# A change to a kernel

A Trainium2 kernel in raw Bass. Each change is traced through the code before it is run; then its result is given, and at the end why.

## The inputs

The reference program's inputs, by name, type and shape:

~~~text
x: float32 [32, 512, 256]
adj: int32 [512, 512]
L0_gnn_W1: float32 [256, 256]
L0_gnn_W2: float32 [256, 256]
L0_gnn_W3: float32 [256, 256]
L1_gnn_W: float32 [256, 256]
L1_gnn_a: float32 [128]
L2_gnn_Wq: float32 [256, 256]
L2_gnn_bq: float32 [256]
L2_gnn_Wk: float32 [256, 256]
L2_gnn_bk: float32 [256]
L2_gnn_Wv: float32 [256, 256]
L2_gnn_bv: float32 [256]
L2_gnn_Wo: float32 [256, 256]
L2_gnn_bo: float32 [256]
L2_gnn_gamma: float32 [256]
L2_gnn_beta: float32 [256]
L3_gnn_W: float32 [4, 256, 64]
L3_gnn_a: float32 [4, 128]
~~~

## The kernel

This version passes the check below. Parts that the changes do not touch are left out, as marked.

~~~python
import concourse.bass as bass
from concourse import mybir
from contextlib import ExitStack
def gnn_stack_kernel(nc, x, adj, W1, W2, W3, gat1_W, gat1_a, Wq, bq, Wk, bk, Wv, bv, Wo, bo,
# ... lines 5 to 14 stand in the diff
    NT = N // P
    KT = C // P
    H = gat3_W.shape[0]
    D = C // H
# ... lines 19 to 25 stand in the diff
    MASKED = -1e30
    LOWEST = -3e38
    QK_SCALE = float(D) ** -0.5
    ctx = ExitStack()
    with ctx:
        def sb(name, shape, dt=f32):
            return ctx.enter_context(nc.sbuf_tensor(name, shape, dt))
        ident = sb("ident", [P, P])
# ... lines 34 to 41 left out
        b_cols = sb("b_cols", [P, 3, KT])
        b_rows = sb("b_rows", [P, 3, C])
        row_any = sb("row_any", [P, NT])
        part_any = sb("part_any", [P, 1])
        all_any = sb("all_any", [1, 1])
        minus_one = sb("minus_one", [P, 1])
# ... lines 48 to 54 stand in the diff
        qT = sets("qT", [P, KT, N])
        qx = sets("qx", [P, NT, QE])
        vals = sets("vals", [P, NT, H * DV])
        pA = sets("pA", [P, NT, N])
        pB = sets("pB", [P, NT, N])
        stats = sets("stats", [P, NT, 6])
        mv = sets("mv", [P, NT, 2])
        rstd = sets("rstd", [P, NT])
        nb = sets("nb", [P, NT])
        rowmax = sets("rowmax", [P, H, NT])
        negmax = sets("negmax", [P, H, NT])
# ... lines 66 to 79 stand in the diff
        elu_b = [[qT[s][:, p, :].rearrange("p (t d) -> p t d", t=NT) for p in range(2)] for s in range(SETS)]
        gat_p = [[pA[s], pB[s]] for s in range(SETS)]
        gat_r = [[qT[s][:, 0, :], qT[s][:, 1, :], hT[s][:, 0, :], hT[s][:, 1, :]] for s in range(SETS)]
        r_dram = {g: [nc.dram_tensor(f"r_dram{g}_{s}", [H * NT, P], f32).ap() for s in range(SETS)] for g in (1, 3)}
        prob2 = [[pA[s], pB[s], pX[0], pX[1]] for s in range(SETS)]
        probT2 = [[pX[2], pA[s], pB[s], pX[2]] for s in range(SETS)]
# ... lines 86 to 91 left out
        ps = ctx.enter_context(nc.psum_tensor("ps", [P, 8, 512], f32))
        def sem(name):
            return ctx.enter_context(nc.semaphore(name))
# ... lines 95 to 101 left out
        setup_ok = sem("setup_ok")
# ... lines 103 to 105 left out
        BANK = {
            "T0": 6, "U": 2, "V0": 6, "E0": 0, "E1": 1, "E2": 4, "E3": 2, "PT0": 1, "PT1": 5, "PT2": 4,
            "PT3": 7, "A": 2, "T1": 0, "Q1.0": 4, "Q1.1": 6, "d1": 2, "bc1": 6, "RT1": 5, "G1.0": 0,
            "G1.1": 4, "G1.2": 1, "G1.3": 5, "T2": 0, "QT": 6, "KT": 0, "V2": 2, "S0.0": 6, "S0.1": 4,
            "S0.2": 6, "S0.3": 4, "S1.0": 0, "S1.1": 6, "S1.2": 0, "S1.3": 2, "PT0.0": 1, "PT0.1": 4,
            "PT0.2": 7, "PT0.3": 3, "PT1.0": 7, "PT1.1": 3, "PT1.2": 2, "PT1.3": 0, "RB0": 3,
            "G2.0": 2, "PT2.0": 4, "PT2.1": 6, "PT2.2": 5, "PT2.3": 1, "PT3.0": 7, "PT3.1": 6,
            "PT3.2": 0, "PT3.3": 5, "RB1": 1, "G2.1": 5, "WO": 2, "T3": 4, "Q3.0": 2, "Q3.1": 6,
            "d3": 6, "bc3": 6, "RT3": 4, "G3.0": 3, "G3.1": 5, "G3.2": 1, "G3.3": 7,
        }
# ... lines 116 to 122 stand in the diff
                t = self.c // SETS
                return t * per + k if self.i is None else self.i * per + (t * per + k)
        class Signal:
            def __init__(self, name, per=1):
                self.per, self.sem = per, sem(name)
            def wait(self, eng, w, k=1):
                if w is not None:
                    eng.wait_ge(self.sem, w.count(self.per, k))
            def wait_apart(self, eng, w, k=1):
                self.wait(eng, w, k)
                eng.sem_inc(waits_done, 1)
        def per_norm(name, per=1, norms=(0, 1, 2, 3, "in")):
            return {n: Signal(f"{name}_{n}", per) for n in norms}
# ... lines 136 to 146 stand in the diff
        hT_ready = per_norm("hT_ready", 1, LAYERS)
        uTp_ready = Signal("uTp_ready")
# ... lines 149 to 162 left out
        agg0_norm = Signal("agg0_norm", NT)
        x1_ready = Signal("x1_ready", 2)
# ... lines 165 to 173 stand in the diff
        gvals_ready = per_gat("gvals_ready", H)
        rT_ready = per_gat("rT_ready")
        rT_out = per_gat("rT_out")
        r_written = per_gat("r_written", 16)
        r_loaded = per_gat("r_loaded", 32)
# ... lines 179 to 196 left out
        v2_ready = Signal("v2_ready")
        s2_ready = [Signal(f"s2_ready{p}", NT) for p in range(2)]
# ... lines 199 to 211 stand in the diff
        inv_ready = Signal("inv_ready", 2)
        agg2_ready = Signal("agg2_ready", 2)
        oT_ready = Signal("oT_ready", 2)
        wop_ready = Signal("wop_ready")
        o_ready = Signal("o_ready")
# ... lines 217 to 232 stand in the diff
            return ap.rearrange("(t p) n -> p t n", p=P)
        CONST_DMAS = [
            (w3[:, :, :], rows(W3)),
            (wgat[:, 0, :, 0:C], rows(gat1_W)),
            *[(wgat[:, 1, k, 0:C].rearrange("p (h d) -> p h d", h=H),
# ... lines 238 to 250 left out
        def rows_in(bank):
            return ps[:, bank:bank + 2, :].rearrange("p b (t c) -> p (b t) c", c=C)
        def slots(eng, first, slot):
            first(Work(0))
            for n in range(1, B + 2):
                slot(*[Work(n - d) if 0 <= n - d < B else None for d in range(SETS + 1)])
# ... lines 257 to 264 stand in the diff
                s, n = w.s, w.count(1, 0)
                if w.i is not None:
                    n = sp.snap(n)
                xg_ready[3].wait(sp, w, 2)
                sp.dma_start(out_dram[n], xc[s][:, :, :]).then_inc(x_stored[s], 16)
            def load_next(w):
                x1_ready.wait(sp, w, 2)
                load(w)
            def spread(w, g):
# ... lines 274 to 276 left out
                rT_out[g].wait(sp, w)
                sp.dma_start(rows_dram, growT[s][:, :]).then_inc(r_written[g].sem, 16)
                r_written[g].wait(sp, w, 16)
# ... lines 280 to 295 stand in the diff
                sp.dma_start(w12[:, k, :, :], rows(src)).then_inc(w12_in, 16)
            sp.dma_start(adj_i[:, :, :], rows(adj)).then_inc(adj_in, 16)
            for dst, src in CONST_DMAS:
# ... lines 299 to 308 stand in the diff
        def _(pool):
            nc.gpsimd.memset(ident[:, :], 0.0).then_inc(ident_ok, 1)
            nc.gpsimd.memset(minus_half[:, :], -0.5).then_inc(ident_ok, 1)
            pool.wait_ge(ident_ok, 2)
            nc.gpsimd.affine_select(out=ident[:, :], in_=ident[:, :], compare_op=ALU.not_equal,
                                    fill=1.0, base=0, pattern=[[-1, P]],
                                    channel_multiplier=1).then_inc(ident_ok, 1)
            def deviation(w, norm):
                if w is None:
                    return
# ... lines 319 to 326 stand in the diff
                if w is None:
                    return
                s = w.s
                values = vals[s][:, :, :].rearrange("p t (h e) -> p t h e", h=H)
                gval_ready[g].wait(pool, w, 2)
                for h in range(H):
                    last = nc.gpsimd.tensor_tensor(
                        values[:, :, h, 0:D], qx[s][:, :, h * D:(h + 1) * D],
                        gval[s][:, 0, :, h:h + 1].broadcast_to([P, NT, D]), ALU.mult)
# ... lines 336 to 341 stand in the diff
                s = w.s
                elu_r[g].wait(pool, w, p + 1)
                nc.gpsimd.tensor_tensor(elu_a[s][p], elu_a[s][p], xc[s][:, :, p * 2 * D:(p + 1) * 2 * D],
                                        ALU.add).then_inc(xr_ready[g].sem, 1)
            def residual0(w, half):
                if w is None:
                    return
                s, t = w.s, slice(2 * half, 2 * half + 2)
# ... lines 350 to 356 stand in the diff
                    return
                s = w.s
                hn_ready[2].wait(pool, w, NT)
                nc.gpsimd.tensor_tensor(
                    xc[s][:, :, :], xc[s][:, :, :],
                    b_rows[:, 2, :].unsqueeze(1).broadcast_to([P, NT, C]), ALU.add).then_inc(xb_ready.sem, 1)
            def residual2(w):
# ... lines 364 to 366 left out
                xb_ready.wait(pool, w)
# ... lines 368 to 391 stand in the diff
        def _(act):
            def normalised(w, norm, t):
# ... lines 394 to 402 stand in the diff
                                     scale=rstd[s][:, t:t + 1]).then_inc(hn_ready[norm].sem, 1)
            def h_transposed(w, layer):
# ... lines 405 to 408 left out
                nc.scalar.copy(hT[w.s][:, :, :], ps[:, bank:bank + 2, :]).then_inc(hT_ready[layer].sem, 1)
            def u_out(w):
# ... lines 411 to 413 left out
                nc.scalar.copy(qT[w.s][:, :, :], ps[:, BANK["U"]:BANK["U"] + 2, :]).then_inc(uT_ready.sem, 1)
            def v_out(w, layer):
# ... lines 416 to 418 left out
                nc.scalar.copy(vals[w.s][:, :, 0:C], rows_in(BANK[f"V{layer}"])).then_inc(
# ... lines 420 to 429 left out
            def weights_out0(w, t):
                if w is None:
                    return
                pT0p_ready.wait(act, w, t + 1)
                nc.scalar.copy(pB[w.s][:, t, :], ps[:, BANK[f"PT{t}"], :]).then_inc(pT0_act.sem, 1)
# ... lines 435 to 443 left out
            def q_out(w, g, half):
# ... lines 445 to 448 left out
                nc.scalar.copy(qx[w.s][:, 2 * half:2 * half + 2, :], ps[:, bank:bank + 2, 0:QE]).then_inc(
                    qx_ready[g].sem, 1)
            def gat_row_exp(w, g):
# ... lines 452 to 454 left out
                gexp_ready[g].wait(act, w, 3)
# ... lines 456 to 465 left out
            def elu_relu(w, g, p):
                if w is None:
                    return
                s = w.s
                z = hn[s][:, :, p * 2 * D:(p + 1) * 2 * D]
                gnorm[g].wait(act, w, 2 * p + 2)
                nc.scalar.activation(elu_a[s][p], z, ACT.Relu).then_inc(elu_r[g].sem, 1)
# ... lines 473 to 479 left out
            def elu_exp(w, g, p):
                if w is None:
                    return
                s = w.s
                elu_m[g].wait(act, w, p + 1)
                nc.scalar.activation(elu_b[s][p], elu_b[s][p], ACT.Exp, scale=-1.0).then_inc(elu_e[g].sem, 1)
# ... lines 486 to 494 left out
            def exp2(w, h, t):
                if w is None:
                    return
                s, row = w.s, prob2[w.s][h][:, t, :]
                if t == 0:
                    shift2.wait(act, w, h // 2 + 1)
                nc.scalar.activation(row, row, ACT.Exp, bias=negmax[s][:, h, t:t + 1], scale=QK_SCALE,
                                     accum_out=rowsum[s][:, h, t:t + 1]).then_inc(p2_ready[h].sem, 1)
            def weights_out2(w, h, t):
                if w is None:
# ... lines 505 to 520 stand in the diff
                rinv2.wait(act, w, p + 1)
                nc.scalar.copy(kT[w.s][:, p, :].rearrange("p (t h d) -> p t h d", t=NT, h=2),
                               rinv[w.s][:, 2 * p:2 * p + 2, :].rearrange("p h t -> p t h").unsqueeze(3)
                               .broadcast_to([P, NT, 2, D])).then_inc(invc_ready.sem, 1)
            def inverse_out(w, p):
# ... lines 526 to 528 left out
                nc.scalar.copy(kT[w.s][:, p, :], ps[:, BANK[f"RB{p}"], :]).then_inc(inv_ready.sem, 1)
            def slot(a, b, c, d):
# ... lines 531 to 539 left out
                exp0(a, 3); weights_out0(a, 2); normalised(b, 2, 3); gat_row_exp(c, 3); gat_exp(c, 3)
                h_transposed(b, 2); relu0(a, 0); relu0(a, 1); relu0(a, 2); relu0(a, 3)
                biased_out(b, "QT", 0); biased_out(b, "QT", 1); biased_out(b, "KT", 0)
                biased_out(b, "KT", 1); normalised(a, 1, 0); normalised(a, 1, 1); normalised(a, 1, 2)
# ... lines 544 to 552 stand in the diff
                nc.scalar.activation(act_probe[:, :], minus_half[:, 0:1], ACT.Exp)
                normalised(a, 0, 0); normalised(a, 0, 1); normalised(a, 0, 2); normalised(a, 0, 3)
                h_transposed(a, 0); u_out(a); exp0(a, 0); exp0(a, 1); weights_out0(a, 0); v_out(a, 0)
                exp0(a, 2); exp0(a, 3); weights_out0(a, 2); relu0(a, 0); relu0(a, 1); relu0(a, 2)
# ... lines 557 to 559 left out
                act.wait_ge(setup_ok, SETUP)
            slots(act, first, slot)
        @block.vector
        def _(dve):
            def statistics(w, norm):
# ... lines 565 to 573 stand in the diff
                    {1: x1_ready, 2: xg_ready[1], 3: x2_ready}[norm].wait(dve, w, 1 if norm == 3 else 2)
                for t in range(NT):
                    last = nc.vector.bn_stats(stats[s][:, t, :], src[:, t, :])
                last.then_inc(stats_ok[norm].sem, 1)
            def mean_and_variance(w, norm):
# ... lines 579 to 581 left out
                stats_ok[norm].wait_apart(dve, w, 1)
                for t in range(NT):
                    last = nc.vector.bn_aggr(mv[s][:, t, :], stats[s][:, t, :])
                last.then_inc(mv_ready[norm].sem, 1)
            def shift_of_norm(w, norm):
# ... lines 587 to 593 stand in the diff
            def masked_max0(w, t):
# ... lines 595 to 602 left out
            def lrelu0(w, t):
                if w is None:
                    return
                row = pA[w.s][:, t, :]
                masked0.wait(dve, w, t + 1)
                nc.vector.scalar_tensor_tensor(out=row, in0=row, scalar=SLOPE, in1=row,
                                               op0=ALU.mult, op1=ALU.max).then_inc(lrelu_ready.sem, 1)
# ... lines 610 to 620 left out
            def weights_out0(w, t):
                if w is None:
                    return
                pT0p_ready.wait(dve, w, t + 1)
                nc.vector.tensor_copy(pB[w.s][:, t, :], ps[:, BANK[f"PT{t}"], :]).then_inc(pT0_dve.sem, 1)
# ... lines 626 to 630 left out
            def gat_max_t(w, g):
                if w is None:
                    return
                s = w.s
# ... lines 635 to 651 stand in the diff
                                        ALU.subtract).then_inc(gexp_ready[g].sem, 1)
                gexp_ready[g].wait(dve, w, 1)
                nc.vector.tensor_scalar(gexp[s][:, 1, :, :], gexp[s][:, 1, :, :], -(1 - SLOPE), 0.0,
                                        ALU.mult, ALU.min).then_inc(gexp_ready[g].sem, 1)
            def gat_rows_out(w, g):
                if w is None:
                    return
                rT_ready[g].wait(dve, w)
                nc.vector.tensor_copy(growT[w.s][:, :], ps[0:H * NT, BANK[f"RT{g}"], 0:P]).then_inc(rT_out[g].sem, 1)
            def gat_weights(w, g, h, *ts):
# ... lines 662 to 680 left out
            def gat_norm(w, g, h):
                if w is None:
                    return
                s = w.s
                agg = ps[:, BANK[f"G{g}.{h}"], 0:NT * DV].rearrange("p (t e) -> p t e", t=NT)
                gagg_ready[g].wait(dve, w, h + 1)
                nc.vector.reciprocal(rinv[s][:, h, :], agg[:, :, D]).then_inc(grinv[g].sem, 1)
                grinv[g].wait(dve, w, h + 1)
                nc.vector.tensor_tensor(
                    hn[s][:, :, h * D:(h + 1) * D], agg[:, :, 0:D],
                    rinv[s][:, h, :].unsqueeze(2).broadcast_to([P, NT, D]), ALU.mult).then_inc(gnorm[g].sem, 1)
            def gat_out(w, g, p):
# ... lines 693 to 697 left out
                nc.vector.scalar_tensor_tensor(
                    out=xc[s][:, :, p * 2 * D:(p + 1) * 2 * D], in0=elu_b[s][p], scalar=minus_one[:, 0:1],
                    in1=elu_a[s][p], op0=ALU.add, op1=ALU.add).then_inc(xg_ready[g].sem, 1)
            def masked_max2(w, p, t, hh):
                if w is None:
                    return
                s, h = w.s, 2 * p + hh
                if hh == 0:
                    s2_ready[p].wait_apart(dve, w, t + 1)
                nc.vector.tensor_tensor_reduce(
                    out=prob2[s][h][:, t, :], in0=ps[:, BANK[f"S{p}.{t}"] + hh, :], in1=mask_nz[:, t, :],
                    scale=1.0, scalar=LOWEST, op0=ALU.add, op1=ALU.max,
                    accum_out=rowmax[s][:, h, t:t + 1]).then_inc(masked2[p].sem, 1)
            def softmax_shift2(w, p):
# ... lines 712 to 714 left out
                masked2[p].wait(dve, w, 2 * NT)
                nc.vector.tensor_scalar(negmax[s][:, hs, :], rowmax[s][:, hs, :],
                                        -QK_SCALE, None, ALU.mult).then_inc(shift2.sem, 1)
            def weights_out2(w, h, t):
                if w is None:
# ... lines 720 to 742 stand in the diff
                s = w.s
                p2_ready[2 * p].wait(dve, w, NT)
                p2_ready[2 * p + 1].wait(dve, w, NT)
                hs = slice(2 * p, 2 * p + 2)
                nc.vector.reciprocal(rinv[s][:, hs, :], rowsum[s][:, hs, :]).then_inc(rinv2.sem, 1)
# ... lines 748 to 754 left out
            def o_out(w):
# ... lines 756 to 758 left out
                nc.vector.tensor_tensor(hn[w.s][:, :, :], rows_in(BANK["WO"]),
                                        b_rows[:, 0, :].unsqueeze(1).broadcast_to([P, NT, C]),
                                        ALU.add).then_inc(o_ready.sem, 1)
# ... lines 762 to 768 left out
            def slot(a, b, c, d):
                statistics(a, 0); inverse_sums2(c, 1); weights_out2(c, 2, 3); weights_out2(c, 3, 0)
                weights_out2(c, 3, 2); mean_and_variance(a, 0); gat_weights(b, 1, 0, 0, 1, 2, 3)
                norm2(c, 0); gat_weights(b, 1, 1, 0); shift_of_norm(a, 0); norm2(c, 1)
                gat_weights(b, 1, 1, 1, 2, 3); gat_weights(b, 1, 2, 0, 1, 2); o_out(c); statistics(c, "in")
                mean_and_variance(c, "in"); gat_weights(b, 1, 2, 3); gat_norm(b, 1, 0)
                gat_weights(b, 1, 3, 0); shift_of_norm(c, "in"); gat_weights(b, 1, 3, 1, 2, 3)
                gat_norm(b, 1, 1); times_gamma(c); gat_norm(b, 1, 2); statistics(c, 3); masked_max0(a, 0)
# ... lines 777 to 783 stand in the diff
                masked_max2(b, 1, 0, 1); gat_weights(c, 3, 0, 1, 2); masked_max2(b, 0, 1, 0)
                masked_max2(b, 0, 1, 1); masked_max2(b, 0, 2, 0); masked_max2(b, 0, 2, 1)
# ... lines 786 to 797 stand in the diff
                nc.vector.tensor_copy(w12T[:, :, :, :].rearrange("p a k c -> p (a k) c"),
                                      ps[:, 0:4, 0:C]).then_inc(setup_ok, 1)
# ... lines 800 to 804 left out
            def product_out():
                dve.wait_ge(setup_pe, 2)
                nc.vector.tensor_copy(wA[:, :, :], ps[:, 4:6, 0:C]).then_inc(setup_ok, 1)
                dve.wait_ge(masks_ok, 2)
            def gat_vectors(g, side):
                dve.wait_ge(bias_in, BIASES)
                dve.wait_ge(consts_in, CONSTS)
                for k in range(KT):
# ... lines 813 to 820 left out
                    nc.vector.reduce_sum(wgat[:, g, k, C + side * H:C + (side + 1) * H],
                                         wa_tmp[:, side, k, :, :], AX.X).then_inc(wa_ok, 1)
            def neighbours():
# ... lines 824 to 826 left out
                nc.vector.reduce_max(row_any[:, :], mask_nz[:, :, :], AX.X).then_inc(poison_ok, 1)
                dve.wait_ge(poison_ok, 1)
                nc.vector.tensor_reduce(part_any[:, :], row_any[:, :], AX.X, ALU.min).then_inc(poison_ok, 1)
            def adjacency_out():
                dve.wait_ge(setup_pe, 3)
                nc.vector.tensor_copy(adjT[:, :, :], ps[:, 0:4, :]).then_inc(setup_ok, 1)
            def bias_out():
                dve.wait_ge(setup_pe, 4)
                nc.vector.tensor_tensor(b_rows[:, 0, :], ps[:, 4, 0:C], b_rows[:, 0, :],
                                        ALU.add).then_inc(setup_ok, 1)
            def least_neighbours():
                dve.wait_ge(setup_pe, 5)
                nc.vector.tensor_reduce(all_any[:, :], ps[0:1, 5, 0:P], AX.X, ALU.min).then_inc(setup_ok, 1)
            def second_vectors(w):
                if w is None or w.c != 1:
                    return
                gat_vectors(1, 0)
                gat_vectors(1, 1)
            def poison():
# ... lines 846 to 849 left out
                nc.vector.tensor_scalar(minus_one[:, :], minus_one[:, :], -1.0, None,
                                        ALU.add).then_inc(setup_ok, 1)
            def first(a):
                statistics(a, 0); mean_and_variance(a, 0); shift_of_norm(a, 0); factors_out(); masks()
                product_out(); masked_max0(a, 0); masked_max0(a, 1); masked_max0(a, 2); lrelu0(a, 0)
                masked_max0(a, 3); softmax_shift0(a); lrelu0(a, 1); lrelu0(a, 2); lrelu0(a, 3)
# ... lines 856 to 862 stand in the diff
        def _(pe):
            def transposed(w, layer, t):
                if w is None:
                    return
                s, bank = w.s, BANK[f"T{layer}"]
                hn_ready[layer].wait(pe, w, t + 1)
                for k in range(KT):
                    last = nc.tensor.transpose(ps[:, bank + k, t * P:(t + 1) * P],
                                               hn[s][:, t, k * P:(k + 1) * P], ident[:, :])
                if t == NT - 1:
                    last.then_inc(hTp_ready[layer].sem, 1)
# ... lines 874 to 914 left out
            def weights_transposed0(w, t):
                if w is None:
                    return
                p0_ready.wait(pe, w, t + 1)
                for j in range(NT):
                    last = nc.tensor.transpose(ps[:, BANK[f"PT{t}"], j * P:(j + 1) * P],
                                               pA[w.s][:, t, j * P:(j + 1) * P], ident[:, :])
                last.then_inc(pT0p_ready.sem, 1)
            def aggregate0(w, t):
                if w is None:
                    return
                s = w.s
                if t == 0:
                    v0_ready.wait(pe, w)
                (pT0_act if t % 2 == 0 else pT0_dve).wait(pe, w, t // 2 + 1)
                for j in range(NT):
                    last = nc.tensor.matmul(rows_in(BANK["A"])[:, t, :], pB[s][:, t, j * P:(j + 1) * P],
                                            vals[s][:, j, 0:C], start=(j == 0), stop=(j == NT - 1))
                if t == NT - 1:
                    last.then_inc(agg0_ready.sem, 1)
            def q_rows(w, g, t):
# ... lines 936 to 938 left out
                    hT_ready[g].wait(pe, w)
# ... lines 940 to 956 stand in the diff
                grow_ready[g].wait(pe, w)
                nc.tensor.transpose(ps[0:H * NT, BANK[f"RT{g}"], 0:P], grow[w.s][:, :, :].rearrange("p h t -> p (h t)"),
                                    ident[:, :]).then_inc(rT_ready[g].sem, 1)
# ... lines 960 to 966 left out
            def gat_aggregate(w, g, h):
# ... lines 968 to 1003 left out
            def weights_transposed2(w, h, t):
                if w is None:
                    return
                p2_ready[h].wait(pe, w, t + 1)
                for j in range(NT):
                    last = nc.tensor.transpose(ps[:, BANK[f"PT{h}.{t}"], j * P:(j + 1) * P],
                                               prob2[w.s][h][:, t, j * P:(j + 1) * P], ident[:, :])
                last.then_inc(pT2p_ready[h].sem, 1)
# ... lines 1012 to 1019 left out
            def aggregate2(w, p):
# ... lines 1021 to 1025 left out
                for h in (2 * p, 2 * p + 1):
                    pT2_act[h].wait(pe, w, 2)
                    pT2_dve[h].wait(pe, w, 2)
# ... lines 1029 to 1045 left out
            def slot(a, b, c, d):
# ... lines 1047 to 1049 left out
                gnorm[3].wait(pe, d, 4); weights_transposed2(c, 3, 0); weights_transposed2(c, 2, 2)
                weights_transposed2(c, 2, 3); weights_transposed2(c, 3, 1); weights_transposed2(c, 3, 2)
                pT2_act[2].wait(pe, c, 2); weights_transposed2(c, 3, 3); inverse_spread(c, 0)
                pT2_dve[2].wait(pe, c, 2); inverse_spread(c, 1); aggregate2(c, 1); gat_aggregate(b, 1, 0)
# ... lines 1054 to 1068 left out
                weights_transposed0(a, 0)
                if a is None:
# ... lines 1071 to 1078 stand in the diff
                agg0_norm.wait(pe, a, 4); v_rows(b, 2, 0); scores2(b, 0, 0); scores2(b, 1, 0)
                rT_out[3].wait(pe, c); scores2(b, 0, 1)
                masked2[0].wait(pe, b, 2); scores2(b, 0, 2); v_rows(b, 2, 1)
                masked2[1].wait(pe, b, 2); transposed(a, 1, 0); v_rows(b, 2, 2); transposed(a, 1, 1)
                v_rows(b, 2, 3); transposed(a, 1, 2)
                masked2[0].wait(pe, b, 4); scores2(b, 0, 3)
                masked2[0].wait(pe, b, 6); scores2(b, 1, 1); transposed(a, 1, 3)
# ... lines 1086 to 1088 left out
                gat_aggregate(c, 3, 0)
                masked2[0].wait(pe, b, 8); q_rows(a, 1, 0); scores2(b, 1, 2)
                gnorm[3].wait(pe, c, 1); scores2(b, 1, 3); q_rows(a, 1, 1)
                masked2[1].wait(pe, b, 4); q_rows(a, 1, 2)
                masked2[1].wait(pe, b, 6); weights_transposed2(b, 0, 0); q_rows(a, 1, 3)
# ... lines 1094 to 1104 stand in the diff
                pT2_act[0].wait(pe, b, 2)
                if a is None and b is None:
                    idle_turns(BANK["G3.3"], 9)
                gat_aggregate(c, 3, 3)
# ... lines 1109 to 1117 left out
            def product():
                pe.wait_ge(setup_ok, 1)
# ... lines 1120 to 1124 left out
                pe.wait_ge(setup_ok, 2)
# ... lines 1126 to 1138 left out
            def poison():
                pe.wait_ge(poison_ok, 2)
                nc.tensor.transpose(ps[0:1, 5, 0:P], part_any[:, 0:1], ident[:, :]).then_inc(setup_pe, 1)
                pe.wait_ge(setup_ok, 4)
                nc.tensor.transpose(ps[:, 5, 0:1], all_any[0:1, 0:1].broadcast_to([1, P]),
                                    ident[0:1, 0:1]).then_inc(setup_pe, 1)
            def first(a):
# ... lines 1146 to 1149 left out
                weights_transposed0(a, 0); weights_transposed0(a, 1); v0_ready.wait(pe, a); aggregate0(a, 0)
                weights_transposed0(a, 2); weights_transposed0(a, 3); aggregate0(a, 1); aggregate0(a, 2)
                pT0_dve.wait(pe, a, 2); aggregate0(a, 3); agg0_norm.wait(pe, a, 4); masked0.wait(pe, a, 1)
                pT0_act.wait(pe, a, 1); pT0_dve.wait(pe, a, 1); pT0_act.wait(pe, a, 2); adjacency()
                bias_row(); poison(); agg0_norm.wait(pe, a, 4); idle_turns(6, 23); pe.wait_ge(setup_ok, 6)
# ... lines 1155 to 1162 stand in the diff
        "L2_gnn_bq", "L2_gnn_Wk", "L2_gnn_bk", "L2_gnn_Wv", "L2_gnn_bv", "L2_gnn_Wo", "L2_gnn_bo",
        "L2_gnn_gamma", "L2_gnn_beta", "L3_gnn_W", "L3_gnn_a"]
# ... lines 1165 to 1179 left out
~~~

## The check

Each version is built for the chip and then run in the instruction-level simulator with its race detector on. The run must end, and the outputs must be finite and agree with the reference within bounds. A version can fail by a data race, a semaphore race, a deadlock, NaN or inf, wrong values, a read of memory that it has not written, or a refusal by the build. The simulator fills memory that was never written with NaN and refuses most reads of bytes that still belong to an earlier tile.

## Change 1, to the kernel above

~~~diff
--- before.py
+++ after.py
@@ -5,10 +5,10 @@
                      gamma, beta, gat3_W, gat3_a, out):
     f32 = mybir.dt.float32
     i32 = mybir.dt.int32
-    u16 = mybir.dt.uint16
     ALU = mybir.AluOpType
     ACT = mybir.ActivationFunctionType
     AX = mybir.AxisListType
+    REDUCE = bass.bass_isa.ReduceOp
     P = 128
     HALF = P // 2
     B, N, C = x.shape
@@ -19,7 +19,6 @@
     QE = C + 2 * H
     DV = D + 1
     SETS = 3
-    X_SETS = 2
     ROUNDS = (B - 2) // SETS
     EPS = 1e-5
     SLOPE = 0.2
@@ -48,7 +47,7 @@
         act_probe = sb("act_probe", [P, 1])
         def sets(name, shape):
             return [sb(f"{name}{s}", shape) for s in range(SETS)]
-        x_in = [sb(f"x_in{s}", [P, NT, C]) for s in range(X_SETS)]
+        x_in = sets("x_in", [P, NT, C])
         xc = sets("xc", [P, NT, C])
         hn = sets("hn", [P, NT, C])
         hT = sets("hT", [P, KT, N])
@@ -66,14 +65,12 @@
         rowsum = sets("rowsum", [P, H, NT])
         rinv = sets("rinv", [P, H, NT])
         dm = sets("dm", [P, H])
-        dmax = sets("dmax", [H, 1])
+        dtop = sets("dtop", [P, H])
         gexp = sets("gexp", [P, 2, NT, H])
         gval = sets("gval", [P, 2, NT, H])
         grow = sets("grow", [P, H, NT])
         growT = sets("growT", [H * NT, P])
         pX = [sb(f"pX{n}", [P, NT, N]) for n in range(3)]
-        SPLIT = ((1, 0), (1, 1))
-        halves = {ht: sb(f"halves{ht[0]}_{ht[1]}", [P, 2, N], u16) for ht in SPLIT}
         kT = [qx[s][:, :, :].rearrange("p t c -> p (t c)")[:, 0:KT * N].rearrange("p (k n) -> p k n", k=KT)
               for s in range(SETS)]
         elu_a = [[qx[s][:, :, p * 2 * D:(p + 1) * 2 * D] for p in range(2)] for s in range(SETS)]
@@ -116,7 +113,7 @@
         SETUP = 6
         class Work:
             def __init__(self, c, i=None):
-                self.c, self.i, self.s, self.x = c, i, c % SETS, c % X_SETS
+                self.c, self.i, self.s = c, i, c % SETS
             def count(self, per, k):
                 return self.c * per + k if self.i is None else self.i * (SETS * per) + (self.c * per + k)
             def turn(self, per, k):
@@ -136,11 +133,12 @@
         def per_gat(name, per=1):
             return {g: Signal(f"{name}_{g}", per) for g in (1, 3)}
         LAYERS = (0, 1, 2, 3)
-        x_loaded = [sem(f"x_loaded{s}") for s in range(X_SETS)]
+        x_loaded = [sem(f"x_loaded{s}") for s in range(SETS)]
         x_stored = [sem(f"x_stored{s}") for s in range(SETS)]
         stats_ok = per_norm("stats_ok")
         mv_ready = per_norm("mv_ready")
-        rstd_ready = per_norm("rstd_ready", 2)
+        var_eps = per_norm("var_eps")
+        rstd_ready = per_norm("rstd_ready")
         nb_ready = per_norm("nb_ready")
         hn_ready = per_norm("hn_ready", NT)
         hTp_ready = per_norm("hTp_ready", 1, LAYERS)
@@ -165,9 +163,7 @@
         qp_ready = per_gat("qp_ready", 2)
         qx_ready = per_gat("qx_ready", 2)
         dm_ready = per_gat("dm_ready")
-        dT_ready = per_gat("dT_ready")
-        dmax_ready = per_gat("dmax_ready")
-        dmax_bc = per_gat("dmax_bc")
+        dtop_ready = per_gat("dtop_ready")
         gexp_ready = per_gat("gexp_ready", 3)
         grow_ready = per_gat("grow_ready")
         gval_ready = per_gat("gval_ready", 2)
@@ -199,13 +195,9 @@
         masked2 = [Signal(f"masked2_{p}", 2 * NT) for p in range(2)]
         shift2 = Signal("shift2", 2)
         p2_ready = [Signal(f"p2_ready{h}", NT) for h in range(H)]
-        pT2p_ready = [Signal(f"pT2p_ready{h}", NT - sum(g == h for g, _ in SPLIT)) for h in range(H)]
-        def turns(h, t):
-            return sum((h, u) not in SPLIT for u in range(t + 1))
+        pT2p_ready = [Signal(f"pT2p_ready{h}", NT) for h in range(H)]
         pT2_act = [Signal(f"pT2_act{h}", NT // 2) for h in range(H)]
         pT2_dve = [Signal(f"pT2_dve{h}", NT // 2) for h in range(H)]
-        halves_ready = {ht: Signal(f"halves_ready{ht[0]}_{ht[1]}") for ht in SPLIT}
-        halvesT_in = {ht: Signal(f"halvesT_in{ht[0]}_{ht[1]}", 16) for ht in SPLIT}
         rinv2 = Signal("rinv2", 2)
         invc_ready = Signal("invc_ready", 2)
         invp_ready = Signal("invp_ready", 2)
@@ -217,16 +209,6 @@
         xb_ready = Signal("xb_ready")
         og_ready = Signal("og_ready")
         x2_ready = Signal("x2_ready")
-        def words(w, h, t):
-            return prob2[w.s][h][:, t, :].bitcast(u16)
-        def split_of(w, h, t):
-            return words(w, h, t).rearrange("p (n q) -> p q n", q=2)
-        def turned(w, h, t):
-            return words(w, h, t).rearrange("p (b n) -> p b n", n=P)
-        def turned_flat(w, h, t):
-            return words(w, h, t).rearrange("p (q n) -> p q n", q=2)
-        def joined(w, h, t):
-            return probT2[w.s][h][:, t, :].bitcast(u16).rearrange("p (n q) -> p q n", q=2)
         x_dram = x.rearrange("b (t p) c -> b p t c", p=P)
         out_dram = out.rearrange("b (t p) c -> b p t c", p=P)
         def rows(ap):
@@ -257,8 +239,11 @@
         block = ctx.enter_context(nc.Block())
         @block.sync
         def _(sp):
-            def load(w, ahead=X_SETS):
-                sp.dma_start(x_in[w.x][:, :, :], x_dram[w.c + ahead]).then_inc(x_loaded[w.x], 16)
+            def load(w, ahead=SETS):
+                s, n = w.s, w.count(1, ahead)
+                if w.i is not None:
+                    n = sp.snap(n)
+                sp.dma_start(x_in[s][:, :, :], x_dram[n]).then_inc(x_loaded[s], 16)
             def store(w):
                 if w is None:
                     return
@@ -280,16 +265,9 @@
                 for dst, first in ((qT[s], 0), (hT[s], 2)):
                     src = rows_dram.rearrange("(o h t) p -> o h (t p)", o=1, h=H)[:, first:first + 2, :]
                     sp.dma_start(dst[:, :, :], src.broadcast_to([P, 2, N])).then_inc(r_loaded[g].sem, 16)
-            def turn_halves(w, h, t):
-                if w is None:
-                    return
-                halves_ready[h, t].wait(sp, w)
-                sp.dma_start_transpose(turned(w, h, t), halves[h, t][:, :, :].rearrange("p q n -> p (q n)")).then_inc(
-                    halvesT_in[h, t].sem, 16)
             def slot(a, b, c, more=True):
                 if more:
                     load_next(a)
-                turn_halves(b, 1, 0); turn_halves(b, 1, 1)
                 spread(a, 1); store(c); spread(b, 3)
             load(Work(0), 0)
             for k, src in enumerate((W1, W2)):
@@ -299,10 +277,10 @@
                 sp.dma_start(dst, src).then_inc(consts_in, 16)
             for s in range(SETS):
                 sp.sem_inc(x_stored[s], 16)
-                if 0 < s < X_SETS:
+                if s > 0:
                     load(Work(s), 0)
             for n in range(B + 2):
-                slot(*[Work(n - d) if 0 <= n - d < B else None for d in range(SETS)], more=n + X_SETS < B)
+                slot(*[Work(n - d) if 0 <= n - d < B else None for d in range(SETS)], more=n + SETS < B)
             for s in range(SETS):
                 sp.wait_ge(x_stored[s], 16 * (1 + len(range(s, B, SETS))))
         @block.gpsimd
@@ -319,8 +297,8 @@
                 s = w.s
                 mv_ready[norm].wait_apart(pool, w, 1)
                 nc.gpsimd.tensor_scalar(rstd[s][:, :], mv[s][:, :, 1], EPS, None,
-                                        ALU.add).then_inc(rstd_ready[norm].sem, 1)
-                rstd_ready[norm].wait(pool, w, 1)
+                                        ALU.add).then_inc(var_eps[norm].sem, 1)
+                var_eps[norm].wait(pool, w)
                 nc.gpsimd.tensor_tensor(rstd[s][:, :], rstd[s][:, :], minus_half[:, :],
                                         ALU.pow).then_inc(rstd_ready[norm].sem, 1)
             def gat_values(w, g):
@@ -336,6 +314,12 @@
                     if h == 0:
                         last = nc.gpsimd.tensor_copy(values[:, :, :, D], gval[s][:, 0, :, :])
                     last.then_inc(gvals_ready[g].sem, 1)
+            def gat_top(w, g):
+                if w is None:
+                    return
+                dm_ready[g].wait(pool, w)
+                nc.gpsimd.partition_all_reduce(dtop[w.s][:, :], dm[w.s][:, :], P, REDUCE.max).then_inc(
+                    dtop_ready[g].sem, 1)
             def gat_residual(w, g, p):
                 if w is None:
                     return
@@ -350,7 +334,7 @@
                 if half == 0:
                     pool.wait_ge(x_stored[s], w.turn(16, 16))
                 agg0_norm.wait(pool, w, 2 * half + 2)
-                nc.gpsimd.tensor_tensor(xc[s][:, t, :], x_in[w.x][:, t, :], hn[s][:, t, :],
+                nc.gpsimd.tensor_tensor(xc[s][:, t, :], x_in[s][:, t, :], hn[s][:, t, :],
                                         ALU.add).then_inc(x1_ready.sem, 1)
             def plus_beta(w):
                 if w is None:
@@ -368,24 +352,17 @@
                 og_ready.wait(pool, w)
                 nc.gpsimd.tensor_tensor(xc[s][:, :, :], xc[s][:, :, :], hn[s][:, :, :],
                                         ALU.add).then_inc(x2_ready.sem, 1)
-            def split_halves(w, h, t):
-                if w is None:
-                    return
-                p2_ready[h].wait(pool, w, t + 1)
-                if w.c:
-                    halvesT_in[h, t].wait(pool, Work(w.c - 1), 16)
-                nc.gpsimd.tensor_copy(halves[h, t][:, :, :], split_of(w, h, t)).then_inc(halves_ready[h, t].sem, 1)
             def slot(a, b, c, d):
                 gat_values(b, 1); deviation(a, 0); deviation(c, "in"); residual2(c); gat_residual(b, 1, 0)
-                deviation(c, 3); gat_residual(b, 1, 1); deviation(b, 2); plus_beta(b); residual0(a, 0)
-                residual0(a, 1); gat_values(c, 3); deviation(a, 1)
-                split_halves(b, 1, 1); gat_residual(c, 3, 0); gat_residual(c, 3, 1)
+                deviation(c, 3); gat_residual(b, 1, 1); deviation(b, 2); plus_beta(b); gat_top(c, 3)
+                residual0(a, 0); residual0(a, 1); gat_values(c, 3); deviation(a, 1); gat_top(a, 1); gat_residual(c, 3, 0)
+                gat_residual(c, 3, 1)
             def load_biases():
                 for dst, src in BIAS_DMAS:
                     pool.dma_start(dst, src, allow_slow_non_contiguous=True).then_inc(bias_in, 16)
             def first(a):
                 pool.wait_ge(ident_ok, 3)
-                deviation(a, 0); load_biases(); residual0(a, 0); residual0(a, 1); deviation(a, 1)
+                deviation(a, 0); load_biases(); residual0(a, 0); residual0(a, 1); deviation(a, 1); gat_top(a, 1)
                 pool.wait_ge(bias_in, BIASES)
             slots(pool, first, slot)
         @block.scalar
@@ -394,9 +371,9 @@
                 if w is None:
                     return
                 s = w.s
-                src = x_in[w.x] if norm == 0 else hn[s] if norm == "in" else xc[s]
+                src = {0: x_in, "in": hn}.get(norm, xc)[s]
                 if t == 0:
-                    rstd_ready[norm].wait(act, w, 2)
+                    rstd_ready[norm].wait(act, w)
                     nb_ready[norm].wait(act, w)
                 nc.scalar.activation(hn[s][:, t, :], src[:, t, :], ACT.Identity if norm == "in" else ACT.Relu,
                                      bias=nb[s][:, t:t + 1],
@@ -505,16 +482,8 @@
                     return
                 if h == 3 and t == 1:
                     agg2_ready.wait(act, w, 1)
-                if h == 2 and t == 0:
-                    pT2_dve[1].wait(act, w, 1)
-                pT2p_ready[h].wait(act, w, turns(h, t))
+                pT2p_ready[h].wait(act, w, t + 1)
                 nc.scalar.copy(probT2[w.s][h][:, t, :], ps[:, BANK[f"PT{h}.{t}"], :]).then_inc(pT2_act[h].sem, 1)
-            def join_halves(w, h, t):
-                if w is None:
-                    return
-                halvesT_in[h, t].wait(act, w, 16)
-                pT2p_ready[0].wait(act, w, t + 1)
-                nc.scalar.copy(joined(w, h, t), turned_flat(w, h, t)).then_inc(pT2_act[h].sem, 1)
             def inverse_columns(w, p):
                 if w is None:
                     return
@@ -544,9 +513,9 @@
                 normalised(a, 1, 3); v_out(b, 2); h_transposed(a, 1); exp2(b, 1, 0); exp2(b, 1, 1)
                 exp2(b, 1, 2); exp2(b, 0, 0); exp2(b, 0, 1); q_out(a, 1, 0); weights_out2(b, 0, 0)
                 exp2(b, 1, 3); q_out(a, 1, 1); exp2(b, 0, 2); exp2(b, 0, 3); exp2(b, 2, 0); elu_min(c, 3, 0)
-                exp2(b, 2, 1); weights_out2(b, 0, 2)
+                pT2p_ready[0].wait(act, b, 2); weights_out2(b, 1, 1); exp2(b, 2, 1); weights_out2(b, 0, 2)
                 gat_row_exp(a, 1); exp2(b, 2, 2); exp2(b, 3, 0); weights_out2(b, 2, 0)
-                join_halves(b, 1, 1); weights_out2(b, 1, 3); elu_relu(c, 3, 0); exp2(b, 3, 1); exp2(b, 2, 3); elu_exp(c, 3, 0)
+                weights_out2(b, 1, 3); elu_relu(c, 3, 0); exp2(b, 3, 1); exp2(b, 2, 3); elu_exp(c, 3, 0)
                 exp2(b, 3, 2); elu_relu(c, 3, 1); elu_min(c, 3, 1); elu_exp(c, 3, 1)
             def first(a):
                 act.wait_ge(ident_ok, 2)
@@ -565,9 +534,9 @@
                 if w is None:
                     return
                 s = w.s
-                src = x_in[w.x] if norm == 0 else hn[s] if norm == "in" else xc[s]
+                src = {0: x_in, "in": hn}.get(norm, xc)[s]
                 if norm == 0:
-                    dve.wait_ge(x_loaded[w.x], 16 * (w.c // X_SETS + 1))
+                    dve.wait_ge(x_loaded[s], w.turn(16, 16))
                 elif norm == "in":
                     o_ready.wait(dve, w)
                 else:
@@ -587,7 +556,7 @@
                 if w is None:
                     return
                 s = w.s
-                rstd_ready[norm].wait(dve, w, 2)
+                rstd_ready[norm].wait(dve, w)
                 nc.vector.scalar_tensor_tensor(
                     out=nb[s][:, :], in0=mv[s][:, :, 0], scalar=-1.0, in1=rstd[s][:, :],
                     op0=ALU.mult, op1=ALU.mult).then_inc(nb_ready[norm].sem, 1)
@@ -635,17 +604,12 @@
                 qx_ready[g].wait(dve, w, 2)
                 nc.vector.reduce_max(dm[s][:, :], qx[s][:, :, C + H:QE].rearrange("p t h -> p h t"),
                                      AX.X).then_inc(dm_ready[g].sem, 1)
-            def gat_max(w, g):
-                if w is None:
-                    return
-                dT_ready[g].wait(dve, w)
-                nc.vector.reduce_max(dmax[w.s][:, :], ps[0:H, BANK[f"d{g}"], 0:P], AX.X).then_inc(dmax_ready[g].sem, 1)
             def gat_shift(w, g):
                 if w is None:
                     return
                 s = w.s
-                top = ps[:, BANK[f"bc{g}"], 0:H].unsqueeze(1).broadcast_to([P, NT, H])
-                dmax_bc[g].wait(dve, w)
+                top = dtop[s][:, :].unsqueeze(1).broadcast_to([P, NT, H])
+                dtop_ready[g].wait(dve, w)
                 nc.vector.tensor_tensor(gexp[s][:, 1, :, :], qx[s][:, :, C:C + H], top,
                                         ALU.add).then_inc(gexp_ready[g].sem, 1)
                 nc.vector.tensor_tensor(gexp[s][:, 0, :, :], qx[s][:, :, C + H:QE], top,
@@ -720,23 +684,8 @@
                     return
                 if h == 3 and t == 0:
                     agg2_ready.wait(dve, w, 1)
-                if h == 2 and t == 1:
-                    pT2_act[1].wait(dve, w, 1)
-                pT2p_ready[h].wait(dve, w, turns(h, t))
+                pT2p_ready[h].wait(dve, w, t + 1)
                 nc.vector.tensor_copy(probT2[w.s][h][:, t, :], ps[:, BANK[f"PT{h}.{t}"], :]).then_inc(pT2_dve[h].sem, 1)
-            def split_halves(w, h, t):
-                if w is None:
-                    return
-                p2_ready[h].wait(dve, w, t + 1)
-                if w.c:
-                    halvesT_in[h, t].wait(dve, Work(w.c - 1), 16)
-                nc.vector.tensor_copy(halves[h, t][:, :, :], split_of(w, h, t)).then_inc(halves_ready[h, t].sem, 1)
-            def join_halves(w, h, t):
-                if w is None:
-                    return
-                halvesT_in[h, t].wait(dve, w, 16)
-                pT2p_ready[0].wait(dve, w, t + 1)
-                nc.vector.tensor_copy(joined(w, h, t), turned_flat(w, h, t)).then_inc(pT2_dve[h].sem, 1)
             def inverse_sums2(w, p):
                 if w is None:
                     return
@@ -777,7 +726,7 @@
                 mean_and_variance(c, 3); gat_norm(b, 1, 3); gat_out(b, 1, 0); masked_max0(a, 1)
                 shift_of_norm(c, 3); masked_max0(a, 2); lrelu0(a, 0); masked_max0(a, 3); gat_out(b, 1, 1)
                 softmax_shift0(a); statistics(b, 2); lrelu0(a, 1); mean_and_variance(b, 2); lrelu0(a, 2)
-                shift_of_norm(b, 2); lrelu0(a, 3); second_vectors(a); weights_out0(a, 1); gat_max_t(c, 3); gat_max(c, 3)
+                shift_of_norm(b, 2); lrelu0(a, 3); second_vectors(a); weights_out0(a, 1); gat_max_t(c, 3)
                 inverse_sum0(a); gat_shift(c, 3); weights_out0(a, 3); gat_rows_out(c, 3); statistics(a, 1)
                 mean_and_variance(a, 1); gat_weights(c, 3, 0, 0); masked_max2(b, 0, 0, 0)
                 masked_max2(b, 0, 0, 1); masked_max2(b, 1, 0, 0); shift_of_norm(a, 1)
@@ -786,12 +735,12 @@
                 gat_weights(c, 3, 0, 3); masked_max2(b, 0, 3, 0); gat_weights(c, 3, 1, 0)
                 masked_max2(b, 0, 3, 1); masked_max2(b, 1, 1, 0); masked_max2(b, 1, 1, 1)
                 softmax_shift2(b, 0); gat_weights(c, 3, 1, 1); gat_norm(c, 3, 0); gat_weights(c, 3, 1, 2)
-                masked_max2(b, 1, 2, 0); masked_max2(b, 1, 2, 1); split_halves(b, 1, 0); gat_weights(c, 3, 1, 3)
+                masked_max2(b, 1, 2, 0); masked_max2(b, 1, 2, 1); gat_weights(c, 3, 1, 3)
                 gat_weights(c, 3, 2, 0, 1); masked_max2(b, 1, 3, 0); gat_weights(c, 3, 2, 2)
                 masked_max2(b, 1, 3, 1); gat_max_t(a, 1); softmax_shift2(b, 1); gat_weights(c, 3, 2, 3)
-                gat_norm(c, 3, 1); gat_max(a, 1); inverse_sums2(b, 0)
+                gat_norm(c, 3, 1); weights_out2(b, 1, 0); inverse_sums2(b, 0)
                 weights_out2(b, 0, 1); gat_shift(a, 1); gat_weights(c, 3, 3, 0, 1, 2); gat_rows_out(a, 1)
-                gat_weights(c, 3, 3, 3); weights_out2(b, 0, 3); join_halves(b, 1, 0); weights_out2(b, 2, 1); weights_out2(b, 1, 2)
+                gat_weights(c, 3, 3, 3); weights_out2(b, 0, 3); weights_out2(b, 2, 1); weights_out2(b, 1, 2)
                 gat_norm(c, 3, 2); gat_norm(c, 3, 3); gat_out(c, 3, 0); gat_out(c, 3, 1)
             def factors_out():
                 dve.wait_ge(setup_pe, 1)
@@ -856,7 +805,7 @@
                 gat_vectors(0, 0); gat_vectors(0, 1); weights_out0(a, 1); inverse_sum0(a)
                 weights_out0(a, 3); neighbours(); bias_out(); least_neighbours(); statistics(a, 1)
                 mean_and_variance(a, 1); shift_of_norm(a, 1); poison(); adjacency_out(); gat_max_t(a, 1)
-                gat_max(a, 1); gat_shift(a, 1); gat_rows_out(a, 1)
+                gat_shift(a, 1); gat_rows_out(a, 1)
                 dve.wait_ge(setup_ok, SETUP)
             slots(dve, first, slot)
         @block.tensor
@@ -940,17 +889,6 @@
                 last = to_row(w, hT, wgat[:, g // 2, :, :], BANK[f"Q{g}.{t // 2}"], t, QE, 1)
                 if t % 2:
                     last.then_inc(qp_ready[g].sem, 1)
-            def gat_max_across(w, g):
-                if w is None:
-                    return
-                dm_ready[g].wait(pe, w)
-                nc.tensor.transpose(ps[0:H, BANK[f"d{g}"], 0:P], dm[w.s][:, :], ident[:, :]).then_inc(dT_ready[g].sem, 1)
-            def gat_max_spread(w, g):
-                if w is None:
-                    return
-                dmax_ready[g].wait_apart(pe, w, 1)
-                nc.tensor.transpose(ps[:, BANK[f"bc{g}"], 0:H], dmax[w.s][:, 0:1].broadcast_to([H, P]),
-                                    ident[0:H, 0:H]).then_inc(dmax_bc[g].sem, 1)
             def gat_rows(w, g):
                 if w is None:
                     return
@@ -1071,8 +1009,8 @@
                     idle_turns(BANK["Q3.0"], 4)
                 q_rows(c, 3, 0); weights_transposed0(a, 1); q_rows(c, 3, 1)
                 v0_ready.wait(pe, a); q_rows(c, 3, 2); transposed(b, 2, 0); q_rows(c, 3, 3)
-                qx_ready[3].wait(pe, c, 1); aggregate0(a, 0); gat_max_across(c, 3); transposed(b, 2, 1)
-                weights_transposed0(a, 2); weights_transposed0(a, 3); gat_max_spread(c, 3)
+                qx_ready[3].wait(pe, c, 1); aggregate0(a, 0); transposed(b, 2, 1)
+                weights_transposed0(a, 2); weights_transposed0(a, 3)
                 transposed(b, 2, 2); aggregate0(a, 1); transposed(b, 2, 3); gat_rows(c, 3); aggregate0(a, 2)
                 pT0_dve.wait(pe, a, 2); qk_columns(b, "QT", 0); aggregate0(a, 3); qk_columns(b, "KT", 0)
                 qk_columns(b, "QT", 1); qk_columns(b, "KT", 1)
@@ -1094,11 +1032,12 @@
                 qx_ready[1].wait(pe, a, 1)
                 if a is None and b is None:
                     idle_turns(BANK["G3.1"], 8)
-                gat_aggregate(c, 3, 1); gat_max_across(a, 1)
-                masked2[1].wait(pe, b, 8); weights_transposed2(b, 0, 1)
-                gat_max_spread(a, 1); weights_transposed2(b, 1, 2)
-                weights_transposed2(b, 0, 2); weights_transposed2(b, 1, 3)
-                weights_transposed2(b, 0, 3)
+                gat_aggregate(c, 3, 1)
+                weights_transposed2(b, 1, 0)
+                masked2[1].wait(pe, b, 8); weights_transposed2(b, 1, 1); weights_transposed2(b, 0, 1)
+                weights_transposed2(b, 1, 2)
+                pT2_dve[1].wait(pe, b, 1); weights_transposed2(b, 0, 2); weights_transposed2(b, 1, 3)
+                pT2_act[1].wait(pe, b, 1); weights_transposed2(b, 0, 3)
                 pT2_dve[0].wait(pe, b, 1); weights_transposed2(b, 2, 0)
                 gexp_ready[1].wait(pe, a, 2); weights_transposed2(b, 2, 1); gat_rows(a, 1)
                 gat_aggregate(c, 3, 2)
@@ -1155,8 +1094,8 @@
                 transposed(a, 1, 0)
                 transposed(a, 1, 1); transposed(a, 1, 2); transposed(a, 1, 3); pe.wait_ge(setup_ok, 5)
                 idle_turns(6, 4); q_rows(a, 1, 0); q_rows(a, 1, 1); q_rows(a, 1, 2); q_rows(a, 1, 3)
-                qx_ready[1].wait(pe, a, 1); pe.wait_ge(setup_ok, 6); gat_max_across(a, 1)
-                gat_max_spread(a, 1); gexp_ready[1].wait(pe, a, 2); pe.wait_ge(setup_ok, 5); gat_rows(a, 1)
+                qx_ready[1].wait(pe, a, 1); pe.wait_ge(setup_ok, 6)
+                gexp_ready[1].wait(pe, a, 2); pe.wait_ge(setup_ok, 5); gat_rows(a, 1)
                 pe.wait_ge(setup_ok, SETUP)
             slots(pe, first, slot)
 _INS = ["x", "adj", "L0_gnn_W1", "L0_gnn_W2", "L0_gnn_W3", "L1_gnn_W", "L1_gnn_a", "L2_gnn_Wq",
~~~

### Trace

1. The hunks in order.
- Names: `u16` and `X_SETS` go, and `REDUCE` comes.
- `x_in` grows from 2 to 3 sets. `dmax` becomes `dtop` [P,H]. `halves` goes.
- `Work.x` goes, and `x_loaded` has 3 semaphores.
- `var_eps` is split out of `rstd_ready`, whose per drops from 2 to 1.
- `dT_ready`, `dmax_ready` and `dmax_bc` become `dtop_ready`.
- `pT2p_ready` has per NT for every head. `turns`, `halves_ready`, `halvesT_in` and the u16 views go.
- Sync: `load` takes its index from `w.count(1, ahead)`, snapped only if `w.i` is not None, and `turn_halves` goes.
- Pool: `deviation` uses `var_eps`, `gat_top` is added, and `split_halves` goes.
- Act: `weights_out2(b, 1, 1)` replaces a join, with a `pT2p_ready[0]` wait.
- Vector: `gat_max` goes, `gat_shift` reads `dtop`, and `weights_out2(b, 1, 0)` replaces a split and a join.
- Tensor: `gat_max_across` and `gat_max_spread` go (banks 2 and 6). `weights_transposed2(b, 1, 0)` and `(b, 1, 1)` come, in banks 7 and 3, with two waits.

2. Can an x load overwrite live rows? The prologue loads chunks 0, 1, 2 into slots 0, 1, 2. Slot n loads chunk n+3 into slot n%3 after `x1_ready.wait(sp, w, 2)`. For c=3, `w.turn(16, 16)` is 1*16+16 = 32, the value after the second load. `x1_ready` comes after both `residual0` halves, the last readers of that slot. The last trip with `n + SETS < B` loads chunk B-1. The load indices and counts agree.

3. Does the split of `rstd_ready` miscount? For chunk c the add makes `var_eps` c+1, Pool waits for it, and the pow makes `rstd_ready` c+1. Act and Vector wait for `count(1, 1)` = c+1. This wait also covers Pool's core-to-core warning. It closes.

4. Is `dtop` written before it is read? `gat_max_t` writes `dm` and raises `dm_ready[g]`. `gat_top` waits, reduces [P,H] over 128 partitions with max, and raises `dtop_ready[g]`. `gat_shift` waits for that before both reads. GpSimd touches only SBUF here, and the Trainium skill gives that engine the cross-partition reductions. The g=3 rewrite of `dm` comes after a `gat_shift` that waited for the g=1 reduction. The g=3 write of `dtop` waits for a later Vector completion than the g=1 reads. Data and reuse are ordered.

5. Does `gat_top` make a cycle? `gat_top(c, 3)` needs `gat_max_t(c, 3)`, which lies ahead of `gat_shift(c, 3)` and of `statistics(a, 1)`, the one that needs `residual0(a)`. `gat_top(a, 1)` precedes `gat_residual(c, 3, 0)`, and Vector reaches `gat_max_t(a, 1)` before `gat_out(c, 3, 0)`. No cycle shows.

6. Are the new transposes safe in SBUF? `probT2[1]` is `pA`, which is also `prob2[0]`. `weights_out2(b, 1, 0)` overwrites `pA` row 0. Its PE producer follows `weights_transposed2(b, 0, 0)`, and matmuls complete in program order. Row 1 on Act is guarded by `pT2p_ready[0].wait(act, b, 2)`. Row 2 follows `weights_out2(b, 0, 3)`, and row 3 follows a wait on head 2's first transpose, behind (0,3) on PE. Those aliases are ordered.

7. What did bank 3 hold before PT1.1? G3.0 is closed by `gnorm[3].wait(pe, c, 1)`. S1.3 covers banks 2 and 3, since `masked_max2` reads `BANK + hh`, and `masked2[1].wait(pe, b, 8)` stands just before `weights_transposed2(b, 1, 1)`. PT0.3, also bank 3, follows `pT2_act[1].wait(pe, b, 1)`. Bank 3 closes.

8. What did bank 7 hold before PT1.0?
- S0.2 and S1.1 use banks 6 and 7. The waits `masked2[0]` 6 and 8 and `masked2[1]` 4 come earlier.
- Q1.1 is bank 6, and `q_out` reads `ps[:, bank:bank + 2, 0:QE]`, so half 1 reads banks 6 and 7. With t = 2 and 3 in that half, `q_rows(a, 1, 3)` supplies the second of the two banks, bank 7.

PE's order in the new slot is: `q_rows(a, 1, 3)`; `qx_ready[1].wait(pe, a, 1)`; `gat_aggregate(c, 3, 1)`; `weights_transposed2(b, 1, 0)`. Take slot n=1, a=Work(1), b=Work(0). `qx_ready[1]` has per 2, so that wait is for 3, which is `q_out(a, 1, 0)`, banks 4 and 5. Only the value 4 would show that `q_out(a, 1, 1)` had read bank 7.

9. Does another wait order that read before the transposes? `weights_transposed2(b, 1, 0)` waits for `p2_ready[1]` at 1, from `exp2(b, 1, 0)`. Act's order is `exp2(b, 1, 0)` ... `q_out(a, 1, 0); weights_out2(b, 0, 0)`, then `exp2(b, 1, 3); q_out(a, 1, 1)`. The exp precedes the read, so it proves nothing about it.

The body of `gat_aggregate` is left out. The head-1 weights it consumes end with `gat_weights(c, 3, 1, 3)` on Vector, which lies ahead of `gat_max_t(a, 1)`, the printed Vector call that waits for `qx_ready` 2. By its place in the order it does not bring the second half along. The wait `masked2[1]` 8 comes after the transpose and does not concern Act.

10. What closed this before? `gat_max_across(a, 1)` waited for `dm_ready[1]`, raised after `qx_ready[g].wait(dve, w, 2)`. It stood before the old `weights_transposed2(b, 0, 1)`, so the first later PE write to bank 7, PT0.2, came after both `q_out` halves. The removal takes this transitive order away, and the new PT1.0 is placed right there. Its four transposes fill all 512 columns of bank 7 while Act may be reading it or have yet to read it. The Trainium skill says TensorE and ScalarE on one bank and quadrant at once collide without arbitration, and that semaphores must guard the bank.

11. Do the added PE waits hang? `pT2_dve[1]` 1 needs `weights_out2(b, 1, 0)`, after `gat_norm(c, 3, 1)`, whose aggregate PE has already issued. `pT2_act[1]` 1 needs head 0's second transpose, issued before it. No cycle appears.

12. The ranking: the loads, counts, `dtop` and aliases hold. The unordered pair is Act's `q_out(a, 1, 1)` read of bank 7 against PE's PT1.0 write, met in the first slot with both a and b. An unseen wait in `gat_aggregate` is the main doubt. The forecast is a data race in PSUM.

Verdict before the run: it fails with a data race (chance of passing: 14 in 100).

### Result

The version failed with a data race.

~~~text
PsumBankConflict: PSUM bank conflict (core 0): Activation READ(ps) and the earlier PE WRITE(ps) both use PSUM bank 7, partitions 0-31, and nothing orders them: the earlier instruction is PE instruction #407 and engine Activation is only synchronized with PE instructions through #403.
Prior Instruction I-16481 :  PE Matmult out=[dt.float32@ps_set+3968:[[4096, 128], [1, 128]]] in=[dt.float32@ident_set:[[128, 128], [1, 128]], dt.float32@pB0_set+384:[[2048, 128], [1, 128]]] start_tensor_calc=True stop_tensor_calc=True is_transpose=True tile_size=(128, 128) tile_position=(0, 0)  update:S[pT2p_ready1]++1
Current Instruction I-2559 : ACT TensorCopy wait:S[qp_ready_1]>=4 out=[dt.float32@qx1_set+528:[[1056, 128], [1, 528]]] in=[dt.float32@ps_set+3072:[[4096, 128], [512, 2], [1, 264]]]  update:S[qx_ready_1]++1
~~~

## Why change 1 failed

Another version passed the same check. Against the failing version:

~~~diff
--- before.py
+++ after.py
@@ -1009,7 +1009,7 @@
                     idle_turns(BANK["Q3.0"], 4)
                 q_rows(c, 3, 0); weights_transposed0(a, 1); q_rows(c, 3, 1)
                 v0_ready.wait(pe, a); q_rows(c, 3, 2); transposed(b, 2, 0); q_rows(c, 3, 3)
-                qx_ready[3].wait(pe, c, 1); aggregate0(a, 0); transposed(b, 2, 1)
+                qx_ready[3].wait(pe, c, 1); aggregate0(a, 0); qx_ready[3].wait(pe, c, 2); transposed(b, 2, 1)
                 weights_transposed0(a, 2); weights_transposed0(a, 3)
                 transposed(b, 2, 2); aggregate0(a, 1); transposed(b, 2, 3); gat_rows(c, 3); aggregate0(a, 2)
                 pT0_dve.wait(pe, a, 2); qk_columns(b, "QT", 0); aggregate0(a, 3); qk_columns(b, "KT", 0)
@@ -1032,7 +1032,7 @@
                 qx_ready[1].wait(pe, a, 1)
                 if a is None and b is None:
                     idle_turns(BANK["G3.1"], 8)
-                gat_aggregate(c, 3, 1)
+                gat_aggregate(c, 3, 1); qx_ready[1].wait(pe, a, 2)
                 weights_transposed2(b, 1, 0)
                 masked2[1].wait(pe, b, 8); weights_transposed2(b, 1, 1); weights_transposed2(b, 0, 1)
                 weights_transposed2(b, 1, 2)
@@ -1094,7 +1094,7 @@
                 transposed(a, 1, 0)
                 transposed(a, 1, 1); transposed(a, 1, 2); transposed(a, 1, 3); pe.wait_ge(setup_ok, 5)
                 idle_turns(6, 4); q_rows(a, 1, 0); q_rows(a, 1, 1); q_rows(a, 1, 2); q_rows(a, 1, 3)
-                qx_ready[1].wait(pe, a, 1); pe.wait_ge(setup_ok, 6)
+                qx_ready[1].wait(pe, a, 1); pe.wait_ge(setup_ok, 6); qx_ready[1].wait(pe, a, 2)
                 gexp_ready[1].wait(pe, a, 2); pe.wait_ge(setup_ok, 5); gat_rows(a, 1)
                 pe.wait_ge(setup_ok, SETUP)
             slots(pe, first, slot)
~~~

The change deletes `gat_max_across(a, 1)`, which waited for `dm_ready[1]`, raised by Vector after `qx_ready[g].wait(dve, w, 2)`. That chain had ordered both `q_out` halves before the later PE writes of bank 7. In its place stands the new `weights_transposed2(b, 1, 0)`, which writes PT1.0, bank 7. The bank still holds the second half of Q1.1: `q_out(a, 1, 1)` reads `ps[:, bank:bank + 2, 0:QE]`, banks 6 and 7.

What precedes the transpose on PE is `qx_ready[1].wait(pe, a, 1)`, which shows only that half 0 (banks 4 and 5) was read, and `p2_ready[1]` from `exp2(b, 1, 0)`, which Act issues before `q_out`. The message names this pair: the last transpose of PT1.0 (offset 3968 = 7*512 + 384) and the copy of [512, 2] from 3072 = 6*512, waiting `qp_ready_1` >= 4, so chunk 1.

The repair's `qx_ready[1].wait(pe, a, 2)` before the transpose orders the read first, a cure. The deciding rule, that two engines on one bank and quadrant must be ordered, is stated by the message and by the Trainium skill, which adds that the hardware does not arbitrate. A chip could be harmed: colliding reads return wrong data, and a late read finds transposed weights.

The trace in hindsight. The forecast was right. Steps 8 to 10 decided it: bank 7 as the second bank of Q1.1, the wait that covers one half, and the removed `dm_ready` chain. Step 9 rested on a left-out body, `gat_aggregate`; the message settles that doubt, since Act's read stayed unordered with the PE write.

To carry over. When a block that waits on a late signal is removed and a new PSUM write takes its place, list every engine read of that bank, including the second bank of a two-bank read, and find the wait on the writing engine that covers the last of them.
